# Twelve-sublayer stack of expert, attention, gated, recurrent and windowed-attention blocks

A Trainium2 kernel in raw Bass, and a series of changes to it. Each change is traced through the code, then its result is given.

The activations stay in SBUF as `x`, 128 features by four batches of 512 tokens, and `plan` walks twelve sublayers over them. A unit is usually one sublayer applied to one batch. For most units the tensor, scalar and vector engines run matching bodies inside `Fori` loops, and `ln_pe`, `ln_act` and `ln_dve` together normalise the input. All sublayers reuse scratch tiles cut from `arena`, which at the start also holds the raw weights that the vector engine scales. Semaphores order everything: the bodies wait mostly on counts computed from their unit, norm and call indices, and `unit_done` separates one unit from the next.

## The inputs

The reference program's inputs, by name, type and shape:

~~~text
L0_attn_x: float32 [4, 512, 128]
L0_attn_Wc_down: float32 [128, 64]
L0_attn_Wq_up: float32 [64, 128]
L0_attn_Wkv_up: float32 [64, 16]
L0_attn_Wc_proj: float32 [128, 128]
L0_ffn_Wg: float32 [128, 8]
L0_ffn_bg: float32 [8]
L0_ffn_We: float32 [8, 128, 128]
L0_ffn_be: float32 [8, 128]
L1_attn_Wq: float32 [128, 128]
L1_attn_bq: float32 [128]
L1_attn_Wk: float32 [128, 128]
L1_attn_bk: float32 [128]
L1_attn_Wv: float32 [128, 128]
L1_attn_bv: float32 [128]
L1_attn_Wo: float32 [128, 128]
L1_attn_bo: float32 [128]
L1_ffn_W_r: float32 [128, 128]
L1_ffn_W_k: float32 [128, 128]
L1_ffn_W_v: float32 [128, 128]
L1_ffn_mu_r: float32 [128]
L1_ffn_mu_k: float32 [128]
L2_attn_Wq: float32 [128, 128]
L2_attn_bq: float32 [128]
L2_attn_Wk: float32 [128, 128]
L2_attn_bk: float32 [128]
L2_attn_Wv: float32 [128, 128]
L2_attn_bv: float32 [128]
L2_attn_Wf: float32 [16, 128]
L2_attn_bf: float32 [16]
L2_attn_Wo: float32 [128, 128]
L2_attn_bo: float32 [128]
L2_ffn_w_gate: int32 [384, 128]
L2_ffn_w_up: int32 [384, 128]
L2_ffn_w_down: int32 [128, 384]
L3_attn_time_decay: float32 [128]
L3_attn_time_first: float32 [128]
L3_attn_time_mix_k: float32 [128]
L3_attn_time_mix_v: float32 [128]
L3_attn_time_mix_r: float32 [128]
L3_attn_Wk: float32 [128, 128]
L3_attn_Wv: float32 [128, 128]
L3_attn_Wr: float32 [128, 128]
L3_attn_Wo: float32 [128, 128]
L3_ffn_Wqkv: float32 [6, 128, 3072]
L3_ffn_q_scale: float32 [6, 64]
L3_ffn_k_scale: float32 [6, 64]
L3_ffn_Wo: float32 [6, 1024, 128]
L3_ffn_ln_g: float32 [6, 128]
L3_ffn_ln_b: float32 [6, 128]
L3_ffn_W1: float32 [6, 128, 682]
L3_ffn_b1: float32 [6, 682]
L3_ffn_W2: float32 [6, 341, 128]
L3_ffn_b2: float32 [6, 128]
~~~

## The kernel

This version passes the check below. Parts that the changes do not touch are left out, as marked.

~~~python
from contextlib import ExitStack
from types import SimpleNamespace
import concourse.bass as bass
from concourse import mybir
F32 = mybir.dt.float32
BF16 = mybir.dt.bfloat16
I32 = mybir.dt.int32
ALU = mybir.AluOpType
ACT = mybir.ActivationFunctionType
AX = mybir.AxisListType
P = 128
NB, T = 4, 512
TILES = T // P
HEADS8, HD8 = 16, 8
QUADS, PERQ = 4, 4
EXPERTS = 8
HID = 384
HBLK = HID // P
DEPTH, LHEADS, LD, WIN = 6, 16, 64, 32
PAIRS = LHEADS // 2
INNER = LHEADS * LD
WPT = P // WIN
DI = 341
DIB = [(0, 128), (128, 128), (256, DI - 256)]
LN_EPS = 1e-5
NORM_FLOOR = 1e-24
FAR = 1e30
ARENA = 20000
SUBLAYERS = ["moe", "mqa", "moe", "chan", "rope", "chan", "swiglu", "forget", "swiglu", "deep", "time", "deep"]
def program(nc, d, out, sublayers):
    with ExitStack() as ctx:
        def sb(name, shape, dt=F32):
            return ctx.enter_context(nc.sbuf_tensor(name, shape, dt))
        psum = ctx.enter_context(nc.psum_tensor("psum", [P, 8 * 512], F32))
        def bank(i):
            return psum[:, i * 512:(i + 1) * 512]
        def banks(i, n):
            return psum[:, i * 512:(i + n) * 512].rearrange("p (n c) -> p n c", c=512)
        fixed = [n for n in d if n != "x" and not n.startswith("deep_")]
        w = SimpleNamespace(**{n: sb("w_" + n, list(d[n].shape), d[n].dtype) for n in fixed if d[n].dtype != I32})
        layered = [n for n in d if n.startswith("deep_")]
        deep_w = [SimpleNamespace(**{n[5:]: sb(f"{n}_{h}", list(d[n].shape[1:])) for n in layered}) for h in range(2)]
        x = sb("x", [P, NB * T])
        z = sb("z", [P, NB * T])
        eps = sb("eps", [P, 1])
        xc = sb("xc", [P, T])
        xc_sq = sb("xc_sq", [P, T])
        std = sb("std", [P, TILES])
        rstd = sb("rstd", [P, TILES])
        xn = sb("xn", [P, 1 + T])
        xn_now, xn_prev = xn[:, 1:1 + T], xn[:, 0:T]
        xs = sb("xs", [P, WIN + T])
        xs_now = xs[:, WIN:WIN + T]
        mx = sb("mx", [P, TILES, P])
        state = sb("state", [P, 2, 1 + T])
        deep_kT = sb("deep_kT", [P, PAIRS, WIN + T])
# ... lines 57 to 62 left out
        top = [0]
        def new(*shape):
            size = 1
            for s in shape:
                size *= s
            a = arena[:, top[0]:top[0] + size]
            top[0] += size
            assert top[0] <= ARENA, top[0]
            if len(shape) == 2:
                a = a.rearrange("p (a b) -> p a b", b=shape[1])
            elif len(shape) == 3:
                a = a.rearrange("p (a b c) -> p a b c", b=shape[1], c=shape[2])
            return a
        raw = {n: new(*d[n].shape[1:]).bitcast(I32) for n in fixed if d[n].dtype == I32}
        def apart(eng):
            eng.sem_inc(g.waits_passed, 1)
        def sems(names):
            return SimpleNamespace(**{n: ctx.enter_context(nc.semaphore(n)) for n in names.split()})
        def link(eng, counter, base):
            n = [0]
            def step(ins):
                n[0] += 1
                ins.then_inc(counter, 1)
                eng.wait_ge(counter, base + n[0])
            return step, n
        g = sems("waits_passed weights_loaded x_loaded pads_zeroed weights_scaled unit_done stored")
        ln = sems("ln_mean_ready ln_centred ln_squared ln_var_ready ln_std_ready ln_rstd_ready ln_rstd_spread ln_normed")
        def unit(b):
            return bass.ds(b * T, T)
        def ln_pe(pe, n, src):
            nc.tensor.matmul(bank(4), w.avg[:, :], src, start=True, stop=True).then_inc(ln.ln_mean_ready, 1)
            pe.wait_ge(ln.ln_squared, n + 1)
            for t in range(TILES):
                last = nc.tensor.matmul(bank(5)[:, t:t + 1], xc_sq[:, t * P:(t + 1) * P], w.avg[:, 0:1],
                                        start=True, stop=True)
            last.then_inc(ln.ln_var_ready, 1)
            pe.wait_ge(ln.ln_rstd_ready, n + 1)
            for t in range(TILES):
                last = nc.tensor.matmul(bank(4)[:, t * P:(t + 1) * P], rstd[:, t:t + 1].broadcast_to([P, P]),
                                        w.ident[:, :], start=True, stop=True)
            last.then_inc(ln.ln_rstd_spread, 1)
        def ln_act(act, n):
            act.wait_ge(ln.ln_centred, n + 1)
            nc.scalar.activation(xc_sq[:, :], xc[:, :], ACT.Square).then_inc(ln.ln_squared, 1)
            act.wait_ge(ln.ln_var_ready, n + 1)
            nc.scalar.activation(std[:, :], bank(5)[:, 0:TILES], ACT.Sqrt, bias=eps[:, :]).then_inc(ln.ln_std_ready, 1)
        def ln_dve(dve, n, src, dst):
            dve.wait_ge(ln.ln_mean_ready, n + 1)
            nc.vector.tensor_tensor(xc[:, :], src, bank(4), ALU.subtract).then_inc(ln.ln_centred, 1)
            dve.wait_ge(ln.ln_std_ready, n + 1)
            nc.vector.reciprocal(rstd[:, :], std[:, :]).then_inc(ln.ln_rstd_ready, 1)
            dve.wait_ge(ln.ln_rstd_spread, n + 1)
            dve.wait_ge(ln.ln_centred, n + 1)
            nc.vector.tensor_tensor(dst, xc[:, :], bank(4), ALU.mult).then_inc(ln.ln_normed, 1)
        cm = sems("cm_step cm_mixed cm_r_ready cm_k_ready cm_r_done cm_relu_done cm_squared cm_v_ready")
        top[0] = 0
        cm_d, cm_r, cm_k, cm_gate, cm_relu, cm_sq, cm_out = (new(T) for _ in range(7))
        CM_STEPS = 2
        def chan_pe(pe, u, n, k, b):
            pe.wait_ge(g.unit_done, u)
            ln_pe(pe, n, x[:, unit(b)])
            pe.wait_ge(cm.cm_mixed, 2 * k + 2)
            nc.tensor.matmul(bank(0), w.cm_wr[:, :], cm_r, start=True, stop=True).then_inc(cm.cm_r_ready, 1)
            nc.tensor.matmul(bank(1), w.cm_wk[:, :], cm_k, start=True, stop=True).then_inc(cm.cm_k_ready, 1)
            pe.wait_ge(cm.cm_squared, k + 1)
            nc.tensor.matmul(bank(2), w.cm_wv[:, :], cm_sq, start=True, stop=True).then_inc(cm.cm_v_ready, 1)
        def chan_act(act, u, n, k, b):
            ln_act(act, n)
            act.wait_ge(cm.cm_r_ready, k + 1)
            nc.scalar.activation(cm_gate, bank(0), ACT.Sigmoid).then_inc(cm.cm_r_done, 1)
            act.wait_ge(cm.cm_k_ready, k + 1)
            nc.scalar.activation(cm_relu, bank(1), ACT.Relu).then_inc(cm.cm_relu_done, 1)
        def chan_dve(dve, u, n, k, b):
# ... lines 136 to 139 left out
            for mu, dst in ((w.cm_mu_r, cm_r), (w.cm_mu_k, cm_k)):
                nc.vector.scalar_tensor_tensor(dst, cm_d, mu[:, 0:1], xn_prev, ALU.mult, ALU.add).then_inc(cm.cm_mixed, 1)
            dve.wait_ge(cm.cm_relu_done, k + 1)
            nc.vector.tensor_tensor(cm_sq, cm_relu, cm_relu, ALU.mult).then_inc(cm.cm_squared, 1)
# ... lines 144 to 152 left out
        SW_UP = [3, 5, 6]
        def swiglu_pe(pe, u, n, k, b):
            pe.wait_ge(g.unit_done, u)
            ln_pe(pe, n, x[:, unit(b)])
            pe.wait_ge(ln.ln_normed, n + 1)
            for j in range(HBLK):
                nc.tensor.matmul(bank(j), gate_w[:, j * P:(j + 1) * P], xn_now, start=True, stop=True).then_inc(sw.sw_gate_ready, 1)
                nc.tensor.matmul(bank(SW_UP[j]), up_w[:, j * P:(j + 1) * P], xn_now, start=True, stop=True).then_inc(sw.sw_up_ready, 1)
            for j in range(HBLK):
                pe.wait_ge(sw.sw_gated, HBLK * k + j + 1)
                last = nc.tensor.matmul(bank(7), down_w[:, j, :], sw_h[:, j, :], start=(j == 0), stop=(j == HBLK - 1))
            last.then_inc(sw.sw_down_ready, 1)
        def swiglu_act(act, u, n, k, b):
            ln_act(act, n)
            for j in range(HBLK):
                act.wait_ge(sw.sw_gate_ready, HBLK * k + j + 1)
                nc.scalar.activation(sw_silu[:, j, :], bank(j), ACT.Silu).then_inc(sw.sw_silu_done, 1)
        def swiglu_dve(dve, u, n, k, b):
            ln_dve(dve, n, x[:, unit(b)], xn_now)
            for j in range(HBLK):
                dve.wait_ge(sw.sw_silu_done, HBLK * k + j + 1)
                dve.wait_ge(sw.sw_up_ready, HBLK * k + j + 1)
                nc.vector.tensor_tensor(sw_h[:, j, :], bank(SW_UP[j]), sw_silu[:, j, :], ALU.mult).then_inc(sw.sw_gated, 1)
            dve.wait_ge(sw.sw_down_ready, k + 1)
            nc.vector.scalar_tensor_tensor(x[:, unit(b)], bank(7), 0.5, x[:, unit(b)], ALU.mult, ALU.add).then_inc(g.unit_done, 1)
            dve.wait_ge(g.unit_done, u + 1)
# ... lines 179 to 181 left out
        G = [P, TILES, EXPERTS]
# ... lines 183 to 186 left out
        MOE_STEPS = 14
        def over(a, shape):
            return a.rearrange("p (n o) -> p n o", o=1).broadcast_to(shape)
        def under(a, shape):
            return a.rearrange("p (o c) -> p o c", o=1).broadcast_to(shape)
        def moe_pe(pe, u, n, k, b):
# ... lines 193 to 218 left out
        def moe_turn(pe, k, t):
            pe.wait_ge(mo.moe_summed, TILES * k + t + 1)
            last = nc.tensor.matmul(bank(7)[:, t * P:(t + 1) * P], moe_acc[:, t % 2, :], w.ident[:, :],
                                    start=False, stop=(t == TILES - 1), skip_group_check=True)
            last.then_inc(mo.moe_out_ready, 1)
        def moe_act(act, u, n, k, b):
            ln_act(act, n)
            act.wait_ge(mo.moe_shifted, k + 1)
            nc.scalar.activation(ex, lo2, ACT.Exp).then_inc(mo.moe_exped, 1)
            act.wait_ge(mo.moe_gates_turned, k + 1)
            nc.scalar.activation(gatesT[0:EXPERTS, :], bank(6)[0:EXPERTS, :], ACT.Copy).then_inc(mo.moe_gates_kept, 1)
        def moe_dve(dve, u, n, k, b):
# ... lines 231 to 252 left out
            assert steps[0] == MOE_STEPS
            nc.vector.tensor_reduce(gsum, ex, AX.X, ALU.add).then_inc(mo2.moe_gsum, 1)
            dve.wait_ge(mo2.moe_gsum, k + 1)
            nc.vector.reciprocal(ginv, gsum).then_inc(mo2.moe_ginv, 1)
# ... lines 257 to 286 left out
        def dense_pe(pe, u, n, k, b, causal, other):
            A = TILES * PERQ
# ... lines 289 to 295 left out
            else:
                src, wq, wk, wv = xn_now, w.ra_wq, w.ra_wk, w.ra_wv
            nc.tensor.matmul(bank(1), wq[:, :], src, start=True, stop=True).then_inc(da.da_q_ready, 1)
            nc.tensor.matmul(bank(2), wk[:, :], src, start=True, stop=True).then_inc(da.da_k_ready, 1)
            for t in range(TILES):
                last = nc.tensor.matmul(bank(3)[:, t * P:(t + 1) * P], src[:, t * P:(t + 1) * P], wv[:, :], start=True, stop=True)
# ... lines 302 to 310 left out
            for qt in range(TILES):
                keys = (qt + 1) * P if causal else T
                for gg in range(PERQ):
                    i = PERQ * qt + gg
                    a = 4 * (i % 2)
                    if i >= 2:
                        pe.wait_ge(da.da_max_kept, A * k + i - 1)
                    for j in range(QUADS):
                        q4 = slice(32 * j, 32 * j + 32)
                        last = nc.tensor.matmul(bank(a + j)[:, 0:keys], da_qT[q4, qt * P:(qt + 1) * P],
                                                da_kTm[q4, gg, 0:keys], start=True, stop=not causal)
                        if causal:
                            last = nc.tensor.matmul(bank(a + j)[:, qt * P:keys], w.identb[:, :], w.later_key_q[:, :],
                                                    start=False, stop=True)
                    last.then_inc(da.da_scores_ready, 1)
            pe.wait_ge(da.da_max_kept, A * k + A)
            for qt in range(TILES):
                last = nc.tensor.matmul(bank(0)[:, qt * P:(qt + 1) * P], mx[:, qt, :], w.ident[:, :], start=True, stop=True)
            last.then_inc(da.da_max_turned, 1)
            pe.wait_ge(da.da_max_copied, k + 1)
            for i in range(A + 1):
                if i < A:
                    kt, gg = i // PERQ, i % PERQ
                    q0 = kt * P if causal else 0
                    for j in range(QUADS):
                        if i >= 1:
                            pe.wait_ge(da.da_probs_ready, QUADS * (A * k + i - 1) + j + 1)
                        q4 = slice(32 * j, 32 * j + 32)
                        nc.tensor.matmul(bank(j)[:, q0:T], da_kTm[q4, gg, kt * P:(kt + 1) * P], da_qT[q4, q0:T],
                                         start=True, stop=False)
                        last = nc.tensor.matmul(bank(j)[:, q0:T], w.row_of[q4, gg, :], da_nm[q4, q0:T],
                                                start=False, stop=not causal)
                        if causal:
                            last = nc.tensor.matmul(bank(j)[:, q0:q0 + P], w.identb[:, :], w.later_key_k[:, :],
                                                    start=False, stop=True)
                        last.then_inc(da.da_st_ready, 1)
                if i >= 1:
                    m = i - 1
                    kt, gg = m // PERQ, m % PERQ
                    q0 = kt * P if causal else 0
                    pe.wait_ge(da.da_probs_ready, QUADS * (A * k + m + 1))
                    for lhs, to in ((da_Vm[:, gg, kt, :], 6), (w.col_of[:, gg, :], 7)):
                        for j in range(QUADS):
                            q4 = slice(32 * j, 32 * j + 32)
                            last = nc.tensor.matmul(bank(to)[q4, q0:T], lhs[:, q4], da_PT[:, m % 2, j, q0:T],
                                                    start=(m == 0), stop=(m == A - 1), skip_group_check=True)
                    last.then_inc(da.da_pv_done, 1)
# ... lines 358 to 360 left out
        def dense_act(act, u, n, k, b, causal, other):
            A = TILES * PERQ
# ... lines 363 to 375 left out
            for i in range(A):
# ... lines 377 to 379 left out
                for j in range(QUADS):
                    act.wait_ge(da.da_st_ready, QUADS * (A * k + i) + j + 1)
                    nc.scalar.activation(da_PT[:, i % 2, j, q0:T], bank(j)[:, q0:T], ACT.Exp).then_inc(da.da_probs_ready, 1)
        def dense_dve(dve, u, n, k, b, causal, other):
            A = TILES * PERQ
# ... lines 385 to 392 left out
            else:
# ... lines 394 to 398 left out
                for m, (kept, src, dst) in enumerate(((da.da_qb_kept, da_qT, da_qT), (da.da_kb_kept, da_kb, da_kT))):
                    dve.wait_ge(kept, kk + 1)
                    nc.vector.tensor_tensor(da_t1, src, cos, ALU.mult).then_inc(da.da_step, 1)
                    dve.wait_ge(da.da_rot_ready, 2 * kk + m + 1)
                    nc.vector.tensor_tensor(da_t2, bank(6 + m), sin, ALU.mult).then_inc(da.da_step, 1)
                    dve.wait_ge(da.da_step, 4 * kk + 2 * m + 2)
                    if m == 0:
                        nc.vector.tensor_tensor(da_t1, da_t1, da_t2, ALU.add).then_inc(da.da_roped, 1)
                        dve.wait_ge(da.da_roped, 2 * kk + 1)
                        nc.vector.tensor_scalar(dst, da_t1, HD8 ** -0.5, None, ALU.mult).then_inc(da.da_q_kept, 1)
                        dve.wait_ge(da.da_q_kept, k + 1)
                    else:
                        nc.vector.tensor_tensor(dst, da_t1, da_t2, ALU.add).then_inc(da.da_roped, 1)
                        dve.wait_ge(da.da_roped, 2 * kk + 2)
                for gg in range(PERQ):
# ... lines 414 to 419 left out
            for qt in range(TILES):
                keys = (qt + 1) * P if causal else T
                for gg in range(PERQ):
                    i = PERQ * qt + gg
                    dve.wait_ge(da.da_scores_ready, A * k + i + 1)
                    nc.vector.tensor_reduce(mx[:, qt, gg:gg + 97:32], banks(4 * (i % 2), 4)[:, :, 0:keys], AX.X,
                                            ALU.max, negate=True).then_inc(da.da_max_kept, 1)
            dve.wait_ge(da.da_pv_done, A * k + A)
            nc.vector.reciprocal(da_inv, bank(7)).then_inc(da.da_inv_kept, 1)
# ... lines 429 to 447 left out
        FO_PAIRS = [(s, r) for s in range(NB) for r in range(s, -1, -1)]
        def forget_in_pe(pe, u, n, k, b):
            pe.wait_ge(g.unit_done, u)
            ln_pe(pe, n, x[:, unit(b)])
            pe.wait_ge(ln.ln_normed, n + 1)
            for i, wt in enumerate((w.fo_wq, w.fo_wk, w.fo_wv, w.fo_wf)):
                nc.tensor.matmul(bank(i), wt[:, :], xn_now, start=True, stop=True).then_inc(fo.fo_proj_ready, 1)
# ... lines 455 to 465 left out
        def forget_in_dve(dve, u, n, k, b):
            ln_dve(dve, n, x[:, unit(b)], xn_now)
            dve.wait_ge(fo.fo_kept, 2 * k + 2)
            nc.vector.tensor_scalar(fo_e, fo_b, 0.0, None, ALU.min).then_inc(fo.fo_floor, 1)
            dve.wait_ge(fo.fo_exped, k + 1)
            for i in range(2):
# ... lines 472 to 478 left out
        def forget_out_pe(pe, u):
            for i, (s, r) in enumerate(FO_PAIRS):
                pe.wait_ge(fo.fo_prod, i + 1)
                if i >= 2:
                    pe.wait_ge(fo2b.fo_used, i - 1)
                nc.tensor.matmul(bank(i % 2), w.head_ones[:, :], fo_pr[:, i % 2, :], start=True, stop=True).then_inc(fo.fo_sum_ready, 1)
                if r == 0:
                    pe.wait_ge(fo.fo_y_ready, s + 1)
                    nc.tensor.matmul(bank(2), w.fo_wo[:, :], fo_y, start=True, stop=True).then_inc(fo.fo_out_ready, 1)
# ... lines 488 to 490 left out
            def at(a, s):
                return a[:, s * T:(s + 1) * T]
# ... lines 493 to 521 left out
        TM_STEPS = 6
        def time_pe(pe, u, n, k, b):
            pe.wait_ge(g.unit_done, u)
            ln_pe(pe, n, x[:, unit(b)])
            for i, (wt, ready) in enumerate(((w.tm_wk, tm.tm_k_ready), (w.tm_wv, tm.tm_v_ready), (w.tm_wr, tm.tm_r_ready))):
                pe.wait_ge(tm.tm_mixed, 3 * k + i + 1)
                nc.tensor.matmul(bank(i), wt[:, :], tm_in[:, i, :], start=True, stop=True).then_inc(ready, 1)
            pe.wait_ge(tm.tm_y_ready, k + 1)
            nc.tensor.matmul(bank(3), w.tm_wo[:, :], tm_y, start=True, stop=True).then_inc(tm.tm_out_ready, 1)
        def time_act(act, u, n, k, b):
            ln_act(act, n)
            act.wait_ge(tm.tm_k_ready, k + 1)
            nc.scalar.activation(tm_ek, bank(0), ACT.Exp).then_inc(tm.tm_ek_kept, 1)
            act.wait_ge(tm.tm_r_ready, k + 1)
            nc.scalar.activation(tm_sr, bank(2), ACT.Sigmoid).then_inc(tm.tm_sr_kept, 1)
# ... lines 537 to 575 left out
        V = new(T // WIN, T)
# ... lines 577 to 595 left out
        def deep_pe(pe, u, n, k, b, h):
            W = deep_w[h]
            wqkv = W.wqkv
            pe.wait_ge(g.unit_done, u)
            pe.wait_ge(de.deep_shifted, 2 * (2 * k) + 2)
            for t in range(TILES + 1):
                if t < TILES:
                    if t >= 1:
                        pe.wait_ge(de.deep_rope_parts, 4 * (TILES * k + t))
                    for c in range(4):
                        last = nc.tensor.matmul(bank(c), xs[:, WIN + t * P:WIN + (t + 1) * P], wqkv[:, c * 512:(c + 1) * 512],
                                                start=True, stop=True)
                    last.then_inc(de.deep_qk_ready, 1)
                for m in range(4):
                    if t < TILES:
                        wi = WPT * t + m
# ... lines 612 to 618 left out
                    if t >= 1:
# ... lines 620 to 624 left out
                        for c in range(4):
                            pair = 4 * m + c
                            last = nc.tensor.matmul(bank(6 + i % 2)[:, c * P:(c + 1) * P],
                                                    roped[:, 2 * pair:2 * pair + 2, :], w.ident[:, :], start=True, stop=True)
                        last.then_inc(de.deep_turned, 1)
            pe.wait_ge(de.deep_turn_kept, 4 * TILES * (k + 1))
            pe.wait_ge(de.deep_v_kept, T // WIN * (k + 1))
            for t in range(TILES + 1):
                if t < TILES:
                    if t >= 2:
                        pe.wait_ge(de.deep_masked, 2 * (TILES * k + t - 1))
                    apart(pe)
                    for pair in range(PAIRS):
                        for j in range(WPT):
                            for r in range(2):
                                r64, wi = slice(64 * r, 64 * r + 64), WPT * t + j
                                last = nc.tensor.matmul(bank(2 * (t % 2) + r)[32 * j:32 * j + 32, pair * 64:pair * 64 + 64],
                                                        qT[r64, pair, wi * WIN:(wi + 1) * WIN],
                                                        deep_kT[r64, pair, wi * WIN:(wi + 2) * WIN], start=True, stop=True)
                    last.then_inc(de.deep_scores_ready, 1)
                if t >= 1:
                    m = t - 1
                    pe.wait_ge(de.deep_probs_ready, TILES * k + m + 1)
                    for half in range(2):
                        if m >= 1:
                            pe.wait_ge(de.deep_probs_kept, 2 * (TILES * k + m - 1) + half + 1)
                        for c in range(4):
                            last = nc.tensor.matmul(bank(4 + half)[:, c * P:(c + 1) * P], probs[:, 4 * half + c, :, :],
                                                    w.ident[:, :], start=True, stop=True)
                        last.then_inc(de.deep_probs_turned, 1)
                    for half in range(2):
                        pe.wait_ge(de.deep_probs_kept, 2 * (TILES * k + m) + half + 1)
                        if m >= 1:
                            pe.wait_ge(de.deep_o_kept, 2 * (TILES * k + m - 1) + half + 1)
                        apart(pe)
                        for c in range(4):
                            pair = 4 * half + c
                            for j in range(WPT):
                                for r in range(2):
                                    r64 = slice(64 * r, 64 * r + 64)
                                    col = c * P + j * WIN
# ... lines 666 to 684 left out
        def deep_act(act, u, n, k, b, h):
            W = deep_w[h]
            act.wait_ge(g.unit_done, u)
            for t in range(TILES + 1):
                if t < TILES:
                    act.wait_ge(de.deep_qk_ready, TILES * k + t + 1)
                    if t >= 1:
                        act.wait_ge(de2.deep_sq_summed, TILES * k + t)
                    for s in range(2):
                        nc.scalar.activation(qk_sq[:, LHEADS * s:LHEADS * (s + 1), :],
                                             psum[:, 1024 * s:1024 * (s + 1)].rearrange("p (h d) -> p h d", d=LD),
                                             ACT.Square).then_inc(de.deep_qk_squared, 1)
                for m in range(4):
                    if t < TILES:
# ... lines 699 to 701 left out
                    if m == 1 and t < TILES:
                        act.wait_ge(de2.deep_clamped, TILES * k + t + 1)
                        nc.scalar.activation(h_std, h_clamped, ACT.Sqrt).then_inc(de.deep_std_ready, 1)
                    if t >= 1:
                        i = 4 * (t - 1) + m
# ... lines 707 to 709 left out
                        dst = qT[:, c0:c0 + 4, tok:tok + P] if m < 2 else deep_kT[:, c0:c0 + 4, WIN + tok:WIN + tok + P]
                        nc.scalar.activation(dst, src, ACT.Copy).then_inc(de.deep_turn_kept, 1)
            for t in range(TILES):
                act.wait_ge(de.deep_less_max, TILES * k + t + 1)
# ... lines 714 to 727 left out
                act.wait_ge(de.deep_gate_ready, 3 * k + j + 1)
                nc.scalar.activation(gelu[0:m, j, :], bank(j)[0:m, :], ACT.Gelu, bias=W.vec[0:m, 6 + j:7 + j]).then_inc(de.deep_gelu_done, 1)
        def deep_dve(dve, u, n, k, b, h):
            W = deep_w[h]
            zb = b * T
            def shift(i):
                apart(dve)
                nc.vector.tensor_copy(xs[0:64, WIN:WIN + T], z[0:64, bass.ds(zb, T)]).then_inc(de.deep_shifted, 1)
                nc.vector.tensor_copy(xs[64:P, WIN + 1:WIN + T], z[64:P, bass.ds(zb, T - 1)]).then_inc(de.deep_shifted, 1)
                dve.wait_ge(de.deep_shifted, 2 * (2 * k + i) + 2)
            shift(0)
            nc.vector.tensor_tensor(tabs, w.rope64[:, :, :, :],
                                    W.scales.rearrange("p (a o) d -> p a o d", o=1).broadcast_to([P, 4, TILES, LD]),
                                    ALU.mult).then_inc(de.deep_tabs_ready, 1)
            dve.wait_ge(de.deep_tabs_ready, k + 1)
            qk = psum[:, 0:2048].rearrange("p (s h d) -> p s h d", s=2, d=LD)
            for t in range(TILES):
                i = TILES * k + t
                dve.wait_ge(de.deep_qk_squared, 2 * i + 2)
                nc.vector.tensor_reduce(h_sum, qk_sq, AX.X, ALU.add).then_inc(de2.deep_sq_summed, 1)
                dve.wait_ge(de2.deep_sq_summed, i + 1)
                nc.vector.tensor_scalar(h_clamped, h_sum, NORM_FLOOR, None, ALU.max).then_inc(de2.deep_clamped, 1)
                if t >= 1:
                    dve.wait_ge(de.deep_turned, 4 * i)
                for s in range(2):
                    hs = slice(LHEADS * s, LHEADS * (s + 1))
                    shape = [P, LHEADS, LD]
                    nc.vector.tensor_tensor(roped[:, hs, :], qk[:, s], under(tabs[:, 2 * s, t, :], shape),
                                            ALU.mult).then_inc(de.deep_rope_parts, 1)
                    swapped = qk[:, s].rearrange("p h (a e) -> p h a e", a=2)[:, :, ::-1, :]
                    sin = tabs[:, 2 * s + 1, t, :].rearrange("p (o a e) -> p o a e", o=1, a=2).broadcast_to([P, LHEADS, 2, LD // 2])
                    nc.vector.tensor_tensor(turned[:, hs, :].rearrange("p h (a e) -> p h a e", a=2), swapped, sin,
                                            ALU.mult).then_inc(de.deep_rope_parts, 1)
                dve.wait_ge(de.deep_rope_parts, 4 * (i + 1))
                nc.vector.tensor_tensor(roped, roped, turned, ALU.add).then_inc(de.deep_summed, 1)
                dve.wait_ge(de.deep_std_ready, i + 1)
                nc.vector.reciprocal(h_inv, h_std).then_inc(de.deep_step, 1)
                dve.wait_ge(de.deep_step, i + 1)
                dve.wait_ge(de.deep_summed, i + 1)
                nc.vector.tensor_tensor(roped, roped, over(h_inv, H2), ALU.mult).then_inc(de.deep_roped, 1)
            R = [P, LHEADS, 2 * WIN]
            flat = probs.rearrange("p a r c -> p (a r) c")
            for t in range(TILES):
                i = TILES * k + t
                mask = w.win_mask[:, 1 if t else 0, :]
                dve.wait_ge(de.deep_scores_ready, i + 1)
                if t >= 1:
# ... lines 775 to 778 left out
                dve.wait_ge(de.deep_masked, 2 * (i + 1))
                nc.vector.tensor_reduce(row_max, flat, AX.X, ALU.max).then_inc(de.deep_max, 1)
                dve.wait_ge(de.deep_max, i + 1)
                nc.vector.tensor_tensor(flat, flat, over(row_max, R), ALU.subtract).then_inc(de.deep_less_max, 1)
                dve.wait_ge(de.deep_exped, i + 1)
                nc.vector.tensor_reduce(row_sum, flat, AX.X, ALU.add).then_inc(de.deep_row_sum, 1)
                dve.wait_ge(de.deep_row_sum, i + 1)
                nc.vector.reciprocal(row_inv, row_sum).then_inc(de.deep_row_inv, 1)
# ... lines 787 to 798 left out
                                               ALU.add, ALU.mult).then_inc(de.deep_hidden_ready, 1)
            dve.wait_ge(de.deep_ffn_ready, k + 1)
            nc.vector.scalar_tensor_tensor(zu, bank(3), W.vec[:, 2:3], zu, ALU.add, ALU.add).then_inc(g.unit_done, 1)
            dve.wait_ge(g.unit_done, u + 1)
        de2 = sems("deep_sq_summed deep_clamped")
        tm3 = sems("tm_const")
        plan, units, norms, seen = [], 1, 0, {}
        for kind in sublayers:
            same = "dense" if kind in ("mqa", "rope") else kind
            plan.append((kind, units, norms, seen.get(same, 0), seen.get(same, 0) - seen.get("only " + kind, 0)))
            if kind == "deep":
                units, norms, many = units + NB + DEPTH * NB + 1, norms + NB + DEPTH * NB, DEPTH * NB
            elif kind == "forget":
                units, norms, many = units + 2 * NB, norms + NB, NB
            else:
                units, norms, many = units + NB, norms + NB, NB
            seen[same] = seen.get(same, 0) + many
            seen["only " + kind] = seen.get("only " + kind, 0) + many
        last_unit = units
        n_fixed = len(fixed)
        block = ctx.enter_context(nc.Block())
        def per_unit(eng, body, u, n, k, *more):
            with eng.Fori(0, NB) as b:
                body(eng, b + u, b + n, b + k, b, *more)
        def deep_pairs(eng, body, u, n, k):
            with eng.Fori(0, DEPTH // 2) as i:
                for h in range(2):
                    with eng.Fori(0, NB) as b:
                        m = i * (2 * NB) + b + h * NB
                        body(eng, m + u, m + n, m + k, b, h, i)
        @block.sync
        def _(sp):
            for b in range(NB):
                sp.dma_start(x[:, b * T:(b + 1) * T], d["x"][:, b * T:(b + 1) * T]).then_inc(g.x_loaded, 16)
            for name in fixed:
                dst = raw[name] if name in raw else vars(w)[name]
                sp.dma_start(dst[tuple(slice(None) for _ in dst.shape)], d[name]).then_inc(g.weights_loaded, 16)
            calls = 0
            for kind, u, n, k, other in plan:
                if kind != "deep":
                    continue
                with sp.Fori(0, DEPTH // 2) as i:
                    for h in range(2):
                        free = u + NB + i * (2 * NB) + (h - 1) * NB
                        sp.wait_ge(g.unit_done, free)
                        for name in layered:
                            dst = vars(deep_w[h])[name[5:]]
                            src = d[name][bass.ds(i * 2 + h, 1)]
                            if len(src.shape) == 3:
                                src = src.rearrange("l p a -> p (l a)")
                            else:
                                src = src.rearrange("l p a b -> p (l a) b")
                            sp.dma_start(dst[tuple(slice(None) for _ in dst.shape)], src).then_inc(deep_loaded[h], 16)
                calls += 1
            sp.wait_ge(g.unit_done, last_unit)
            sp.dma_start(out, x[:, :]).then_inc(g.stored, 16)
            sp.wait_ge(g.stored, 16)
        N_DEEP = 16 * len(layered)
        def deep_waits(eng, call, i, h):
            eng.wait_ge(deep_loaded[h], i * N_DEEP + (call * DEPTH // 2 + 1) * N_DEEP)
        @block.gpsimd
        def _(pool):
            nc.gpsimd.memset(xn[:, 0:1], 0.0).then_inc(g.pads_zeroed, 1)
            nc.gpsimd.memset(xs[:, 0:WIN + 1], 0.0).then_inc(g.pads_zeroed, 1)
            nc.gpsimd.memset(mx[:, :, :], 0.0).then_inc(g.pads_zeroed, 1)
            nc.gpsimd.memset(state[:, :, 0:1], 0.0).then_inc(g.pads_zeroed, 1)
            nc.gpsimd.memset(deep_kT[:, :, 0:WIN], 0.0).then_inc(g.pads_zeroed, 1)
            nc.gpsimd.memset(eps[:, :], LN_EPS).then_inc(g.pads_zeroed, 1)
        PADS = 6
        def ready(eng):
            eng.wait_ge(g.x_loaded, 16 * NB)
            eng.wait_ge(g.weights_loaded, 16 * n_fixed)
            eng.wait_ge(g.pads_zeroed, PADS)
        @block.tensor
        def _(pe):
            ready(pe)
            pe.wait_ge(g.weights_scaled, 2)
            call = 0
            for kind, u, n, k, other in plan:
                if kind == "moe":
                    per_unit(pe, moe_pe, u, n, k)
                elif kind == "chan":
                    per_unit(pe, chan_pe, u, n, k)
                elif kind == "swiglu":
                    per_unit(pe, swiglu_pe, u, n, k)
                elif kind in ("mqa", "rope"):
                    per_unit(pe, dense_pe, u, n, k, kind == "mqa", other)
                elif kind == "time":
                    per_unit(pe, time_pe, u, n, k)
                elif kind == "forget":
                    per_unit(pe, forget_in_pe, u, n, k)
                    forget_out_pe(pe, u + NB)
                elif kind == "deep":
                    with pe.Fori(0, NB) as b:
                        pe.wait_ge(g.unit_done, b + u)
                        ln_pe(pe, b + n, x[:, unit(b)])
                    def body(eng, u_, n_, k_, b, h, i):
                        deep_waits(eng, call, i, h)
                        deep_pe(eng, u_, n_, k_, b, h)
                    deep_pairs(pe, body, u + NB, n + NB, k)
                    call += 1
        @block.scalar
        def _(act):
            ready(act)
            nc.scalar.activation(eu[:, :], w.tm_first[:, :], ACT.Exp).then_inc(tm3.tm_const, 1)
            nc.scalar.activation(ew[:, :], w.tm_decay[:, :], ACT.Exp).then_inc(tm3.tm_const, 1)
            act.wait_ge(tm3.tm_const, 2)
            nc.scalar.activation(ew[:, :], ew[:, :], ACT.Exp, scale=-1.0).then_inc(tm3.tm_const, 1)
            call = 0
            for kind, u, n, k, other in plan:
                if kind == "moe":
                    per_unit(act, moe_act, u, n, k)
                elif kind == "chan":
                    per_unit(act, chan_act, u, n, k)
                elif kind == "swiglu":
                    per_unit(act, swiglu_act, u, n, k)
                elif kind in ("mqa", "rope"):
                    per_unit(act, dense_act, u, n, k, kind == "mqa", other)
                elif kind == "time":
                    per_unit(act, time_act, u, n, k)
                elif kind == "forget":
                    per_unit(act, forget_in_act, u, n, k)
                elif kind == "deep":
                    with act.Fori(0, NB) as b:
                        ln_act(act, b + n)
                    def body(eng, u_, n_, k_, b, h, i):
                        deep_waits(eng, call, i, h)
                        deep_act(eng, u_, n_, k_, b, h)
                    deep_pairs(act, body, u + NB, n + NB, k)
                    call += 1
        @block.vector
        def _(dve):
            ready(dve)
            for src, dst in ((raw["sw_gate"], gate_w), (raw["sw_up"], up_w), (raw["sw_down"], down_w)):
                whole = tuple(slice(None) for _ in dst.shape)
                done = g.unit_done if dst is down_w else g.weights_scaled
                nc.vector.tensor_scalar(dst[whole], src[whole], 1.0 / 127.0, None, ALU.mult).then_inc(done, 1)
            dve.wait_ge(tm3.tm_const, 3)
            call = 0
            for kind, u, n, k, other in plan:
                if kind == "moe":
                    per_unit(dve, moe_dve, u, n, k)
                elif kind == "chan":
                    per_unit(dve, chan_dve, u, n, k)
                elif kind == "swiglu":
                    per_unit(dve, swiglu_dve, u, n, k)
                elif kind in ("mqa", "rope"):
                    per_unit(dve, dense_dve, u, n, k, kind == "mqa", other)
                elif kind == "time":
                    per_unit(dve, time_dve, u, n, k)
                elif kind == "forget":
                    per_unit(dve, forget_in_dve, u, n, k)
                    forget_out_dve(dve, u + NB)
                elif kind == "deep":
                    with dve.Fori(0, NB) as b:
                        ln_dve(dve, b + n, x[:, unit(b)], z[:, unit(b)])
                        dve.wait_ge(ln.ln_normed, b + (n + 1))
                        nc.vector.tensor_copy(h_sum[:, 0:1], rstd[:, 0:1]).then_inc(g.unit_done, 1)
                    def body(eng, u_, n_, k_, b, h, i):
                        deep_waits(eng, call, i, h)
                        deep_dve(eng, u_, n_, k_, b, h)
                    deep_pairs(dve, body, u + NB, n + NB, k)
                    nc.vector.scalar_tensor_tensor(x[:, :], z[:, :], 0.5, x[:, :], ALU.mult, ALU.add).then_inc(g.unit_done, 1)
                    dve.wait_ge(g.unit_done, u + NB + DEPTH * NB + 1)
                    call += 1
def constants(np):
    import ml_dtypes
    f = np.float32
    p = np.arange(P)
    c = {"ident": np.eye(P, dtype=f), "avg": np.full((P, P), 1.0 / P, f)}
    c["identb"] = np.eye(P).astype(ml_dtypes.bfloat16)
    c["head_ones"] = (p[:, None] // HD8 == p[None, :] // HD8).astype(f)
    c["later_key_q"] = np.where(p[None, :] > p[:, None], -FAR, 0).astype(ml_dtypes.bfloat16)
    c["later_key_k"] = np.where(p[:, None] > p[None, :], -FAR, 0).astype(ml_dtypes.bfloat16)
    of = (p // HD8) % PERQ
    gg = np.arange(PERQ)
    c["row_mask"] = (of[:, None] == gg).astype(f)
    c["col_of"] = np.broadcast_to((gg[:, None] == of[None, :]).astype(f), (P, PERQ, P)).copy()
    c["row_of"] = np.broadcast_to((p[:, None] % 32 == gg)[:, :, None], (P, PERQ, P)).astype(f)
    rot = np.zeros((P, P), f)
    ev = p[::2]
    rot[ev + 1, ev] = -1.0
    rot[ev, ev + 1] = 1.0
    c["rot8"] = rot
    inv = (1.0 / f(10000.0) ** (np.arange(0, HD8, 2, dtype=f) / f(HD8))).astype(f)
    ang = np.arange(T, dtype=f)[None, :] * inv[(p % HD8) // 2][:, None]
    c["rope8"] = np.stack([np.cos(ang), np.sin(ang)], 1).astype(f)
    c["moe_order"] = np.broadcast_to(np.arange(EXPERTS, 0, -1, dtype=f), (P, EXPERTS)).copy()
    q, k = (p % WIN)[:, None], np.arange(2 * WIN)[None, :]
    band = (k >= q) & (k <= q + WIN)
    first = band & ((p[:, None] >= WIN) | (k >= WIN))
    c["win_mask"] = np.stack([np.where(first, 0, -FAR), np.where(band, 0, -FAR)], 1).astype(f)
    half = np.arange(0, LD, 2, dtype=f)
    t = np.arange(T, dtype=f)
    fr = t[:, None] * (1.0 / f(10000.0) ** (half / f(LD))).astype(f)[None, :]
    base = (half + f(0.4 * LD)) / f(1.4 * LD)
    sc = (base[None, :] ** ((t - T // 2) / f(WIN // 2))[:, None]).astype(f)
    fr, sc = np.concatenate([fr, fr], 1), np.concatenate([sc, sc], 1)
    sign = np.where(np.arange(LD) < LD // 2, -1.0, 1.0).astype(f)
    cos, sin = np.cos(fr).astype(f), np.sin(fr).astype(f) * sign
    tab = np.stack([cos * sc * 8, sin * sc * 8, cos / sc, sin / sc], 0).astype(f)
    c["rope64"] = np.ascontiguousarray(tab.reshape(4, TILES, P, LD).transpose(2, 0, 1, 3))
    return c
def laid_out(np, v):
    L = {}
# ... lines 1004 to 1012 left out
    L["mqa_k"] = np.tile(v["L0_attn_Wkv_up"][:, :HD8], (1, HEADS8))
    L["mqa_v"] = np.tile(v["L0_attn_Wkv_up"][:, HD8:], (1, HEADS8))
# ... lines 1015 to 1048 left out
def kernel(**inputs):
# ... lines 1050 to 1056 left out
    d = {k: nc.dram_tensor("in_" + k, a.shape, mybir.dt.from_np(a.dtype), kind="ExternalInput").ap()
         for k, a in arrays.items()}
    out = nc.dram_tensor("out_0_dram", (P, NB * T), F32, kind="ExternalOutput").ap()
# ... lines 1060 to 1063 left out
~~~

## The check

Each version is built for the chip and then run in the instruction-level simulator with its race detector on. The run must end, and the outputs must be finite and agree with the reference within bounds. A version can fail by a data race (a PSUM bank conflict among them), a semaphore race, a deadlock, NaN or inf, wrong values, a read of memory that it has not written, or a refusal by the build. The simulator fills memory that was never written with NaN and refuses most reads of bytes that still belong to an earlier tile.

## Change 1, to the kernel above

~~~diff
--- before.py
+++ after.py
@@ -74,8 +74,6 @@
                 a = a.rearrange("p (a b c) -> p a b c", b=shape[1], c=shape[2])
             return a
         raw = {n: new(*d[n].shape[1:]).bitcast(I32) for n in fixed if d[n].dtype == I32}
-        def apart(eng):
-            eng.sem_inc(g.waits_passed, 1)
         def sems(names):
             return SimpleNamespace(**{n: ctx.enter_context(nc.semaphore(n)) for n in names.split()})
         def link(eng, counter, base):
@@ -85,7 +83,7 @@
                 ins.then_inc(counter, 1)
                 eng.wait_ge(counter, base + n[0])
             return step, n
-        g = sems("waits_passed weights_loaded x_loaded pads_zeroed weights_scaled unit_done stored")
+        g = sems("weights_loaded x_loaded pads_zeroed weights_scaled unit_done stored")
         ln = sems("ln_mean_ready ln_centred ln_squared ln_var_ready ln_std_ready ln_rstd_ready ln_rstd_spread ln_normed")
         def unit(b):
             return bass.ds(b * T, T)
@@ -633,7 +631,6 @@
                 if t < TILES:
                     if t >= 2:
                         pe.wait_ge(de.deep_masked, 2 * (TILES * k + t - 1))
-                    apart(pe)
                     for pair in range(PAIRS):
                         for j in range(WPT):
                             for r in range(2):
@@ -656,7 +653,6 @@
                         pe.wait_ge(de.deep_probs_kept, 2 * (TILES * k + m) + half + 1)
                         if m >= 1:
                             pe.wait_ge(de.deep_o_kept, 2 * (TILES * k + m - 1) + half + 1)
-                        apart(pe)
                         for c in range(4):
                             pair = 4 * half + c
                             for j in range(WPT):
@@ -731,7 +727,6 @@
             W = deep_w[h]
             zb = b * T
             def shift(i):
-                apart(dve)
                 nc.vector.tensor_copy(xs[0:64, WIN:WIN + T], z[0:64, bass.ds(zb, T)]).then_inc(de.deep_shifted, 1)
                 nc.vector.tensor_copy(xs[64:P, WIN + 1:WIN + T], z[64:P, bass.ds(zb, T - 1)]).then_inc(de.deep_shifted, 1)
                 dve.wait_ge(de.deep_shifted, 2 * (2 * k + i) + 2)
@@ -802,7 +797,7 @@
             dve.wait_ge(g.unit_done, u + 1)
         de2 = sems("deep_sq_summed deep_clamped")
         tm3 = sems("tm_const")
-        plan, units, norms, seen = [], 1, 0, {}
+        plan, units, norms, seen = [], 0, 0, {}
         for kind in sublayers:
             same = "dense" if kind in ("mqa", "rope") else kind
             plan.append((kind, units, norms, seen.get(same, 0), seen.get(same, 0) - seen.get("only " + kind, 0)))
@@ -872,7 +867,7 @@
         @block.tensor
         def _(pe):
             ready(pe)
-            pe.wait_ge(g.weights_scaled, 2)
+            pe.wait_ge(g.weights_scaled, 3)
             call = 0
             for kind, u, n, k, other in plan:
                 if kind == "moe":
@@ -931,8 +926,7 @@
             ready(dve)
             for src, dst in ((raw["sw_gate"], gate_w), (raw["sw_up"], up_w), (raw["sw_down"], down_w)):
                 whole = tuple(slice(None) for _ in dst.shape)
-                done = g.unit_done if dst is down_w else g.weights_scaled
-                nc.vector.tensor_scalar(dst[whole], src[whole], 1.0 / 127.0, None, ALU.mult).then_inc(done, 1)
+                nc.vector.tensor_scalar(dst[whole], src[whole], 1.0 / 127.0, None, ALU.mult).then_inc(g.weights_scaled, 1)
             dve.wait_ge(tm3.tm_const, 3)
             call = 0
             for kind, u, n, k, other in plan:
~~~

This change removes `apart` and the `waits_passed` semaphore, moves the `down_w` scaling's increment from `unit_done` to `weights_scaled`, starts `units` at 0 and raises `pe`'s opening wait to 3. Two things are to be checked: whether every wait on `unit_done` matches a count that starts at 0, and whether all three scalings have read `raw` before any engine writes over that part of `arena`.

The increment of the `down_w` scaling, which had been the 1 in `units`, has left `unit_done`, and `plan` now gives the first sublayer u = 0. `chan_pe` and `swiglu_pe` wait for `u`, and `swiglu_dve` adds one and waits for `u + 1`. An ordinary sublayer counts 4, forget 8 and deep 4 + 24 + 1 = 29: the `h_sum` copies, the `deep_dve` calls and the final residual. `free` and `last_unit` come from the same running sum, which ends at 36 + 8 + 58 = 102. Count and thresholds both moved down by one, so they agree.

Each of the three `tensor_scalar` instructions adds one to `weights_scaled`, and `pe` waits for 3. Its first matmul therefore follows every read of `raw` and the write of `down_w`. `ln_dve` waits for `ln_mean_ready` from `ln_pe`, and `ln_act` waits for `ln_centred` from `ln_dve`, so both engines start the first unit behind that wait. `xc`, `xc_sq`, `std` and `rstd` are `sb` tensors outside `arena`. `apart` contained a `sem_inc`, which holds no instruction back.

Verdict: it passes the check.

Result: the version passed the check.

## Change 2, on top of change 1

~~~diff
--- before.py
+++ after.py
@@ -867,7 +867,7 @@
         @block.tensor
         def _(pe):
             ready(pe)
-            pe.wait_ge(g.weights_scaled, 3)
+            pe.wait_ge(g.weights_scaled, 2)
             call = 0
             for kind, u, n, k, other in plan:
                 if kind == "moe":
~~~

This change lowers `pe`'s opening wait on `weights_scaled` from 3 to 2, while the vector engine still increments it once for each of three scalings. Two things are to be checked: whether the write of `down_w` is ordered before the matmuls of `swiglu_pe` that read it, and whether `raw["sw_down"]` has been read before the first unit writes over its part of `arena`.

The scaling into `down_w` is the third on the vector engine, so `pe` can pass `weights_scaled` at 2 while it still runs. The reader is the `bank(7)` matmul of `swiglu_pe`. Six sublayers of four units precede swiglu, so its first unit waits for `unit_done` at 24, and its `ln_pe` waits for `ln_rstd_ready`. Those increments belong to vector instructions issued after the scaling. The Trainium skill's PSUM page calls the Vector queue strict FIFO and says an increment on an engine instruction fires at completion. The write of `down_w` is finished long before the matmul.

`raw["sw_down"]` is read by that third scaling. The first unit's `ln_dve` then issues the subtract into `xc`, behind the scaling in the same queue, and it raises `ln_centred`. `ln_act` waits for that before its Square. The vector engine goes on only at `ln_std_ready`, which passes through `ln_squared` and `ln_var_ready` and so also starts at the subtract. Up to there the writes go to `xc`, `xc_sq` and `std`, separate `sb` tensors. Later writes into `arena` follow the read.

Verdict: it passes the check.

Result: the version passed the check.

## Change 3, to the kernel above

~~~diff
--- before.py
+++ after.py
@@ -1,5 +1,5 @@
+from collections import namedtuple
 from contextlib import ExitStack
-from types import SimpleNamespace
 import concourse.bass as bass
 from concourse import mybir
 F32 = mybir.dt.float32
@@ -37,9 +37,15 @@
         def banks(i, n):
             return psum[:, i * 512:(i + n) * 512].rearrange("p (n c) -> p n c", c=512)
         fixed = [n for n in d if n != "x" and not n.startswith("deep_")]
-        w = SimpleNamespace(**{n: sb("w_" + n, list(d[n].shape), d[n].dtype) for n in fixed if d[n].dtype != I32})
+        passing = ["later_key_q", "later_key_k", "sw_gate", "sw_up", "sw_down"]
+        kept = {n: sb("w_" + n, list(d[n].shape), d[n].dtype) for n in fixed if n not in passing}
+        w = namedtuple("Weights", kept)(**kept)
+        identb = sb("identb", [P, P], BF16)
+        later_key_q = sb("later_key_q", [P, P], BF16)
+        later_key_k = sb("later_key_k", [P, P], BF16)
         layered = [n for n in d if n.startswith("deep_")]
-        deep_w = [SimpleNamespace(**{n[5:]: sb(f"{n}_{h}", list(d[n].shape[1:])) for n in layered}) for h in range(2)]
+        deep_kept = [{n: sb(f"{n}_{h}", list(d[n].shape[1:])) for n in layered} for h in range(2)]
+        deep_w = [namedtuple("Layer", [n[5:] for n in layered])(*deep_kept[h].values()) for h in range(2)]
         x = sb("x", [P, NB * T])
         z = sb("z", [P, NB * T])
         eps = sb("eps", [P, 1])
@@ -73,11 +79,12 @@
             elif len(shape) == 3:
                 a = a.rearrange("p (a b c) -> p a b c", b=shape[1], c=shape[2])
             return a
-        raw = {n: new(*d[n].shape[1:]).bitcast(I32) for n in fixed if d[n].dtype == I32}
+        raw = {n: new(*d[n].shape[1:]).bitcast(d[n].dtype) for n in passing}
         def apart(eng):
             eng.sem_inc(g.waits_passed, 1)
         def sems(names):
-            return SimpleNamespace(**{n: ctx.enter_context(nc.semaphore(n)) for n in names.split()})
+            names = names.split()
+            return namedtuple("Semaphores", names)(*[ctx.enter_context(nc.semaphore(n)) for n in names])
         def link(eng, counter, base):
             n = [0]
             def step(ins):
@@ -320,7 +327,7 @@
                         last = nc.tensor.matmul(bank(a + j)[:, 0:keys], da_qT[q4, qt * P:(qt + 1) * P],
                                                 da_kTm[q4, gg, 0:keys], start=True, stop=not causal)
                         if causal:
-                            last = nc.tensor.matmul(bank(a + j)[:, qt * P:keys], w.identb[:, :], w.later_key_q[:, :],
+                            last = nc.tensor.matmul(bank(a + j)[:, qt * P:keys], identb[:, :], later_key_q[:, :],
                                                     start=False, stop=True)
                     last.then_inc(da.da_scores_ready, 1)
             pe.wait_ge(da.da_max_kept, A * k + A)
@@ -341,7 +348,7 @@
                         last = nc.tensor.matmul(bank(j)[:, q0:T], w.row_of[q4, gg, :], da_nm[q4, q0:T],
                                                 start=False, stop=not causal)
                         if causal:
-                            last = nc.tensor.matmul(bank(j)[:, q0:q0 + P], w.identb[:, :], w.later_key_k[:, :],
+                            last = nc.tensor.matmul(bank(j)[:, q0:q0 + P], identb[:, :], later_key_k[:, :],
                                                     start=False, stop=True)
                         last.then_inc(da.da_st_ready, 1)
                 if i >= 1:
@@ -831,7 +838,7 @@
             for b in range(NB):
                 sp.dma_start(x[:, b * T:(b + 1) * T], d["x"][:, b * T:(b + 1) * T]).then_inc(g.x_loaded, 16)
             for name in fixed:
-                dst = raw[name] if name in raw else vars(w)[name]
+                dst = raw[name] if name in raw else kept[name]
                 sp.dma_start(dst[tuple(slice(None) for _ in dst.shape)], d[name]).then_inc(g.weights_loaded, 16)
             calls = 0
             for kind, u, n, k, other in plan:
@@ -842,7 +849,7 @@
                         free = u + NB + i * (2 * NB) + (h - 1) * NB
                         sp.wait_ge(g.unit_done, free)
                         for name in layered:
-                            dst = vars(deep_w[h])[name[5:]]
+                            dst = deep_kept[h][name]
                             src = d[name][bass.ds(i * 2 + h, 1)]
                             if len(src.shape) == 3:
                                 src = src.rearrange("l p a -> p (l a)")
@@ -872,7 +879,7 @@
         @block.tensor
         def _(pe):
             ready(pe)
-            pe.wait_ge(g.weights_scaled, 2)
+            pe.wait_ge(g.weights_scaled, 5)
             call = 0
             for kind, u, n, k, other in plan:
                 if kind == "moe":
@@ -933,6 +940,9 @@
                 whole = tuple(slice(None) for _ in dst.shape)
                 done = g.unit_done if dst is down_w else g.weights_scaled
                 nc.vector.tensor_scalar(dst[whole], src[whole], 1.0 / 127.0, None, ALU.mult).then_inc(done, 1)
+            nc.vector.tensor_copy(later_key_q[:, :], raw["later_key_q"]).then_inc(g.weights_scaled, 1)
+            nc.vector.tensor_copy(later_key_k[:, :], raw["later_key_k"]).then_inc(g.weights_scaled, 1)
+            nc.vector.tensor_copy(identb[:, :], w.ident[:, :]).then_inc(g.weights_scaled, 1)
             dve.wait_ge(tm3.tm_const, 3)
             call = 0
             for kind, u, n, k, other in plan:
@@ -962,14 +972,12 @@
                     dve.wait_ge(g.unit_done, u + NB + DEPTH * NB + 1)
                     call += 1
 def constants(np):
-    import ml_dtypes
     f = np.float32
     p = np.arange(P)
     c = {"ident": np.eye(P, dtype=f), "avg": np.full((P, P), 1.0 / P, f)}
-    c["identb"] = np.eye(P).astype(ml_dtypes.bfloat16)
     c["head_ones"] = (p[:, None] // HD8 == p[None, :] // HD8).astype(f)
-    c["later_key_q"] = np.where(p[None, :] > p[:, None], -FAR, 0).astype(ml_dtypes.bfloat16)
-    c["later_key_k"] = np.where(p[:, None] > p[None, :], -FAR, 0).astype(ml_dtypes.bfloat16)
+    c["later_key_q"] = np.where(p[None, :] > p[:, None], -FAR, 0).astype(f)
+    c["later_key_k"] = np.where(p[:, None] > p[None, :], -FAR, 0).astype(f)
     of = (p // HD8) % PERQ
     gg = np.arange(PERQ)
     c["row_mask"] = (of[:, None] == gg).astype(f)
~~~

This change loads `later_key_q` and `later_key_k` as float32 into `arena`, casts them and `ident` to bf16 tensors on the vector engine, and replaces `SimpleNamespace` with named tuples. Two things are to be checked: whether `weights_scaled` reaching 5 covers every new copy before `arena` is reused, and whether each name in `fixed` still reaches its own destination through `raw` or `kept`.

On the vector engine two scalings, for `gate_w` and `up_w`, raise `weights_scaled`, and the `down_w` scaling raises `unit_done`. Three `tensor_copy` instructions into `later_key_q`, `later_key_k` and `identb` add three more, so the count ends at 5. `pe` waits for exactly 5, hence all copies have completed before its first matmul. `ln_dve` needs `ln_mean_ready` from that matmul, and `ln_act` needs `ln_centred` from `ln_dve`, so the first unit reuses `arena` only after the masks were read out. The raw tiles take 3 × 384 + 2 × 128 = 1408 of 20000 columns.

`kept` takes every name of `fixed` outside `passing`, and `raw` takes the five in `passing`; `raw[name] if name in raw else kept[name]` therefore finds one destination each. `n_fixed` is `len(fixed)`, so the load count follows the removal of `identb` from `constants`. The masks are now built as `f`, and `.bitcast(d[n].dtype)` gives the destination that same dtype, so the sync-queue DMA casts nothing. `deep_kept[h].values()` fills `Layer` in the order of `layered`.

Verdict: it passes the check.

Result: the version passed the check.

## Change 4, on top of change 1

~~~diff
--- before.py
+++ after.py
@@ -753,6 +753,9 @@
                     sin = tabs[:, 2 * s + 1, t, :].rearrange("p (o a e) -> p o a e", o=1, a=2).broadcast_to([P, LHEADS, 2, LD // 2])
                     nc.vector.tensor_tensor(turned[:, hs, :].rearrange("p h (a e) -> p h a e", a=2), swapped, sin,
                                             ALU.mult).then_inc(de.deep_rope_parts, 1)
+                nc.vector.tensor_reduce(h_sum, qk_sq, AX.X, ALU.add).then_inc(de2.deep_sq_summed, 1)
+                dve.wait_ge(de2.deep_sq_summed, i + 1)
+                nc.vector.tensor_scalar(h_clamped, h_sum, NORM_FLOOR, None, ALU.max).then_inc(de2.deep_clamped, 1)
                 dve.wait_ge(de.deep_rope_parts, 4 * (i + 1))
                 nc.vector.tensor_tensor(roped, roped, turned, ALU.add).then_inc(de.deep_summed, 1)
                 dve.wait_ge(de.deep_std_ready, i + 1)
~~~

This change repeats the reduce into `h_sum` and the clamp into `h_clamped` after the rope products in `deep_dve`, with their increments and a wait. Two things are to be checked: whether the counts of `deep_sq_summed` and `deep_clamped` match the thresholds of their waits, and whether `qk_sq` and `h_clamped` are never written while the other engine still reads them.

Each tile now raises `deep_sq_summed` and `deep_clamped` twice, while the thresholds still count one per tile. In the first tile the second `dve.wait_ge(de2.deep_sq_summed, i + 1)` asks for 1, which the first reduce already gave. The counts do not match.

At t = 1 `deep_act` needs `deep_sq_summed` at 1, so its Square may rewrite `qk_sq` under the second reduce. Its Sqrt at `deep_clamped` 1 may read `h_clamped` under the second clamp. Both are faults.

A third buffer meets its fault first. In the first tile the vector engine reduces into `h_sum`, waits for `deep_sq_summed` at 1, and issues the clamp that reads `h_sum`. Four products follow, then the added reduce writes `h_sum`. At t = 0 the `deep_turned` wait is skipped, so the last wait covers the first reduce and not the clamp. The write is unordered against that read. On a chip the four products lie between them, so `h_sum` alone may come to no harm there, but the detector asks for a semaphore; it stops here, before the other two.

Verdict: it fails with a data race.

Result: the version failed with a data race.

~~~text
RaceCondition: Single-core race (core 0)
WRITE(arena) without proper synchronization with prior op READ(arena) which is DVE instruction #760, but this WRITE is only synchronized with DVE instructions through #759.
Prior Instruction I-8613 : DVE TensorScalarPtr wait:S[deep_sq_summed]>=R[DVE_tmp_8610] out=[dt.float32@arena_set+19488:[[20000, 128], [1, 32]]] in=[dt.float32@arena_set+19456:[[20000, 128], [1, 32]], 0.000000000000000000000001] op0=AluOpType.max reverse0=False op1=AluOpType.bypass reverse1=False apply_transpose=False is_tensor_scalar_addr=False is_scalar_tensor_tensor=False is_tensor_tensor_scan=False negate_second_output=False  update:S[deep_clamped]++1
[cut]
~~~
